# A change to a kernel

A Trainium2 kernel in raw Bass. Each change is traced through the code before it is run; then its result is given, and at the end why.

## The inputs

The reference program's inputs, by name, type and shape:

~~~text
L0_attn_x: float32 [2, 2048, 128]
L0_attn_Wq: float32 [8, 128, 128]
L0_attn_bq: float32 [8, 128]
L0_attn_Wk: float32 [8, 128, 128]
L0_attn_bk: float32 [8, 128]
L0_attn_Wv: float32 [8, 128, 128]
L0_attn_bv: float32 [8, 128]
L0_attn_Wo: float32 [8, 128, 128]
L0_attn_bo: float32 [8, 128]
L0_attn_ln1_s: float32 [8, 128]
L0_attn_ln1_b: float32 [8, 128]
L0_attn_Wf1: float32 [8, 128, 512]
L0_attn_bf1: float32 [8, 512]
L0_attn_Wf2: float32 [8, 512, 128]
L0_attn_bf2: float32 [8, 128]
L0_attn_ln2_s: float32 [8, 128]
L0_attn_ln2_b: float32 [8, 128]
L0_ffn_Wr: float32 [128, 8]
L0_ffn_W1: float32 [8, 128, 512]
L0_ffn_b1: float32 [8, 512]
L0_ffn_W2: float32 [8, 512, 128]
L0_ffn_b2: float32 [8, 128]
~~~

## The kernel

This version passes the check below. Parts that the changes do not touch are left out, as marked.

~~~python
import concourse.bass as bass
from concourse import mybir
from contextlib import ExitStack
L, D, F, E = 8, 128, 512, 8
T, P = 4096, 128
SEQ_TILES = 4
TS = 512
TILES = T // TS
STEPS = L * TILES
TT = T // P
MT = TT + E - 1
MTP = MT + 1
FC = F // P
EPS_LN, EPS_IN, EPS_Z = 1e-6, 1e-5, 1e-6
CQ, CK, CV, CF1 = 0, D, 2 * D, 3 * D
SCOLS = 3 * D + F
CO, CF2, CP = 0, D, D + F
BQ, BK, BV, BO, S1C, B1C, BF2, S2C, B2C, BF1 = range(10)
WCOLS = CP + 9 + FC
PAIRS = MTP // 2
MCOLS = 2 * F + FC
def build(nc, x, spack, wpack, wr, mpack, b2, out):
    f32, f32r, bf16, i32, u32 = mybir.dt.float32, mybir.dt.float32r, mybir.dt.bfloat16, mybir.dt.int32, mybir.dt.uint32
    ALU, ACT, AX = mybir.AluOpType, mybir.ActivationFunctionType, mybir.AxisListType
    ctx = ExitStack()
    with ctx:
        def sb(name, shape, dt=f32):
            return ctx.enter_context(nc.sbuf_tensor(name, shape, dt))
        def sem(name):
            return ctx.enter_context(nc.semaphore(name))
        xs = nc.dram_tensor("moe_in", (MTP * P, D), f32, kind="Internal").ap()
        ys = nc.dram_tensor("moe_out", (MTP * P, D), f32, kind="Internal").ap()
# ... lines 33 to 44 left out
        qz = sb("qz", [P, TILES, TS])
        mq = sb("mq", [P, 4, TS])
        kvz = sb("kvz", [P, 8, TS])
        kz, vz = kvz[:, 0:4, :], kvz[:, 4:8, :]
# ... lines 49 to 63 left out
        kvp = sb("kvp", [P, TILES])
        ks = sb("ks", [P, 2, 6])
        nwo = sb("nwo", [P, 2, D])
        bo2 = sb("bo2", [P, 2])
# ... lines 68 to 101 left out
        my = sb("my", [P, 2, D])
        res = qz[:, 0:4, :].rearrange("p g (a d) -> p g a d", d=D)
        zero = nil[:, 0:TS]
        B = [ctx.enter_context(nc.psum_tensor(f"bank{i}", [P, TS], f32)) for i in range(8)]
        QKV, OB, O2, TOK, HB = B[0:2], B[2], B[3], B[4:6], B[6:8]
        in_x, in_w, in_r = [sem(f"in_x{i}") for i in range(4)], [sem(f"in_w{i}") for i in range(2)], sem("in_r")
        in_s, wh_d, wl_d, xh_d, xl_d, x1h_d, x1l_d = (sem(n) for n in ("in_s", "wh_d", "wl_d", "xh_d", "xl_d", "x1h_d", "x1l_d"))
        consts = sem("consts")
        st0_d, ag0_d, ve0_d, rs0_d, xn_d = sem("st0_d"), sem("ag0_d"), sem("ve0_d"), sem("rs0_d"), sem("xn_d")
        xn_T, xT_d, logits_d, rchain, rexp = sem("xn_T"), sem("xT_d"), sem("logits_d"), sem("rchain"), sem("rexp")
        rdiff, onehot_d, counts_d, slots_d, expid_d = sem("rdiff"), sem("onehot_d"), sem("counts_d"), sem("slots_d"), sem("expid_d")
        zeroed, scattered, gathered = sem("zeroed"), [sem(f"scattered{i}") for i in range(2)], sem("gathered")
        m_w = [sem(f"m_w{i}") for i in range(2)]
        m_T, m_xT, m_f1, m_h, m_f2, m_y, m_st = sem("m_T"), sem("m_xT"), sem("m_f1"), sem("m_h"), sem("m_f2"), sem("m_y"), sem("m_st")
        qkv_mm, qkv_ev, min_d, exp_k, exp_q = (sem(n) for n in ("qkv_mm", "qkv_ev", "min_d", "exp_k", "exp_q"))
        K_d, KV_d, Q_d, cchain, coef_d, nwo_d, bo_mm, bo_d = (sem(n) for n in
            ("K_d", "KV_d", "Q_d", "cchain", "coef_d", "nwo_d", "bo_mm", "bo_d"))
        ln_d, s_d, eq_d = sem("ln_d"), sem("s_d"), sem("eq_d")
        o_mm, o_gelu, h_mm, h_gelu, f2_mm, f2_gelu = (sem(n) for n in ("o_mm", "o_gelu", "h_mm", "h_gelu", "f2_mm", "f2_gelu"))
        y_d, tok_d, bn_d, ag_d, ve_d, rs_d, nrm_d, feat_d, xo_d = ([sem(f"{n}{i}") for i in (1, 2)] for n in
            ("y_d", "tok_d", "bn_d", "ag_d", "ve_d", "rs_d", "nrm_d", "feat_d", "xo_d"))
        fin_T, fin_r1, fin_r2, fin_st = sem("fin_T"), sem("fin_r1"), sem("fin_r2"), [sem(f"fin_st{i}") for i in range(4)]
        block = ctx.enter_context(nc.Block())
        LOOP = range(2, 50)
        PSTEPS = (2, 4, 6, 8, 12, 14)
        PTURN = len(PSTEPS)
        def steps(eng, step, first=-6):
            for j in range(first, LOOP.start):
                step(j, lambda k: 0)
            with eng.Fori(0, len(LOOP) // 16, 1) as turn:
                scaled = {k: eng.snap(turn * int(16 * k)) for k in (0.125, 0.25, PTURN / 16, 1, 1.25, 2, 3, 4, 6, 18)}
                n = scaled.get
                for j in range(LOOP.start, LOOP.start + 16):
                    step(j, n)
            for j in range(LOOP.stop, STEPS + 2):
                step(j, lambda k: 0)
        def ok(i):
            return 0 <= i < STEPS
        def pair(j):
            if j < LOOP.start:
                return None
            if j < LOOP.stop:
                k = (j - LOOP.start) % 16
                return PTURN * ((j - LOOP.start) // 16) + PSTEPS.index(k) if k in PSTEPS else None
            p = PTURN * (len(LOOP) // 16) + (j - LOOP.stop) // 2
            return p if j % 2 == 0 and p < PAIRS else None
        def by_vector(j):
            return j % 2 == 1 or pair(j) is not None
        def bank(a, c):
            return QKV[(3 * a + c) % 2][:, :]
        def tile_of(i):
            return slice(i % TILES * TS, (i % TILES + 1) * TS)
        def lay(i):
            return i // TILES % 2
        def vec(i, c):
            return w[:, lay(i), CP + c:CP + c + 1]
        def seq(i):
            return i // SEQ_TILES % 2
        def nseq(i, n):
            return n(0.25) + i // SEQ_TILES + 1
        def wait_input(eng, a, n):
            if a >= TILES:
                eng.wait_ge(xo_d[1], n(1) + a - TILES + 1)
            else:
                eng.wait_ge(xT_d, a + 1)
            if a >= 1:
                eng.wait_ge(qkv_mm, n(3) + 3 * a)
        def finished(j):
            return {61: (0, 1), 62: (2,), 63: (3, 4), 64: (5,), 65: (6,)}.get(j, ())
        @block.sync
        def _(eng):
# ... lines 173 to 183 left out
            def split_weights(m):
                eng.wait_ge(wl_d, m)
                eng.dma_start(wst[:, :], spack[bass.ds(m, 1), :, :].rearrange("l p c -> p (l c)")).then_inc(in_s, 16)
            def load_experts(row):
                for i in range(2):
                    ex = eng.value_load(exi[0:1, bass.ds(row + i, 1)], min_val=0, max_val=E - 1)
                    eng.dma_start(wm[:, i, :], mpack[bass.ds(ex, 1), :, :].rearrange("e p c -> p (e c)")).then_inc(m_w[i], 16)
                    eng.dma_start(b2r[0:1, i, :], b2[bass.ds(ex, 1), :]).then_inc(m_w[i], 16)
                    eng.dma_start(mx[:, i, :], xs[bass.ds((row + i) * P, P), :]).then_inc(m_w[i], 16)
            def step(j, n):
                if j == 1:
                    eng.wait_ge(expid_d, 1)
                    for half in scattered:
                        eng.wait_ge(half, 16 * TT // 2)
                    load_experts(0)
                if j % TILES == TILES - 1 and 0 < (j + 9) // TILES < L:
                    split_weights(n(0.125) + (j + 9) // TILES)
                if (j + 7) % TILES == 0 and (j + 7) // TILES < L:
                    m = (j + 7) // TILES
                    if m >= 2:
                        eng.wait_ge(xo_d[1], n(1) + j - 1)
                        eng.dma_start(w[:, m % 2, :], wpack[bass.ds(n(0.125) + m, 1), :, :].rearrange("l p c -> p (l c)")).then_inc(in_w[m % 2], 16)
                p = pair(j)
                if p is not None:
                    eng.wait_ge(m_f2, n(PTURN / 16) + p + 1)
                    if p + 1 < PAIRS:
                        load_experts(n(PTURN / 16) * 2 + 2 * (p + 1))
                    eng.wait_ge(m_y, n(PTURN / 16) + p + 1)
                    eng.dma_start(ys[bass.ds((n(PTURN / 16) + p) * (2 * P), 2 * P), :].rearrange("(i p) d -> p i d", i=2), my[:, :, :]).then_inc(m_st, 16)
# ... lines 213 to 220 left out
        def _(eng):
# ... lines 222 to 228 left out
            eng.memset(ones_r[:, :], 1.0).then_inc(consts, 1)
            eng.iota(w8[:, :], [[-1, E]], base=E, channel_multiplier=0, allow_small_or_imprecise_dtypes=True).then_inc(consts, 1)
            eng.iota(tix[:, :], [[1, MTP]], base=0, channel_multiplier=0, allow_small_or_imprecise_dtypes=True).then_inc(consts, 1)
            eng.wait_ge(consts, 10)
            eng.affine_select(out=ident[:, :], in_=ident[:, :], compare_op=ALU.not_equal, fill=1.0,
# ... lines 234 to 236 left out
            def split_weights(a, n):
                eng.wait_ge(in_s, n(2) + 2 * a + 16)
                eng.tensor_tensor(out=wh[:, lay(a), :], in0=wst[:, :], in1=nil[:, :], op=ALU.add).then_inc(wh_d, 1)
                eng.wait_ge(wh_d, n(0.125) + a // TILES + 1)
                eng.tensor_tensor(out=wl[:, lay(a), :], in0=wst[:, :], in1=wh[:, lay(a), :].bitcast(f32), op=ALU.subtract).then_inc(wl_d, 1)
            for c in range(4):
                part = slice(8 * c, 8 * c + 8)
                eng.wait_ge(ag0_d, c + 1)
                eng.tensor_scalar(rs0[:, 0, part], ag0[:, part, 1], EPS_IN, 1.0, ALU.add, ALU.mult).then_inc(ve0_d, 1)
                eng.wait_ge(ve0_d, c + 1)
                eng.tensor_tensor(out=rs0[:, 1, part], in0=rs0[:, 0, part], in1=mhalf[:, part], op=ALU.pow).then_inc(rs0_d, 1)
            split_weights(0, lambda k: 0)
            SCATTER = {-3: (4,), -2: (5, 6), -1: (7, 0), 0: (1, 2), 1: (3,)}
            def scatter(first):
                for t in range(first, first + 4):
                    eng.indirect_dma_start(xs, bass.IndirectOffsetOnAxis(ap=slot[:, t:t + 1], axis=0),
                                           xn[:, t, :], None).then_inc(scattered[t // (TT // 2)], 16)
            def norm_root(g, i, n):
                eng.wait_ge(ag_d[i], n(1) + g + 1)
                eng.tensor_tensor(out=ve[:, i, :], in0=ag[:, i, :, 1], in1=epst[:, :], op=ALU.add).then_inc(ve_d[i], 1)
                eng.wait_ge(ve_d[i], n(1) + g + 1)
                eng.tensor_tensor(out=rstd[:, i, :], in0=ve[:, i, :], in1=mhalf[:, 0:4], op=ALU.pow).then_inc(rs_d[i], 1)
            def gather(j, part):
                if not 57 <= j < 61:
                    return
                if part[0] == 0:
                    eng.wait_ge(m_st, 16 * PAIRS)
                    eng.wait_ge(KV_d, j + 4)
                groups = (*range(4 * (j - 57), 4 * (j - 56)), *range(4 * (j - 53), 4 * (j - 52)))
                for t in (groups[i] for i in part):
                    eng.indirect_dma_start(xg[:, t, :], None, ys,
                                           bass.IndirectOffsetOnAxis(ap=slot[:, t:t + 1], axis=0)).then_inc(gathered, 16)
            def step(j, n):
                a = j + 6
                if ok(j - 2):
                    norm_root(j - 2, 1, n)
                if ok(j):
                    norm_root(j, 0, n)
                if j == -3:
                    eng.wait_ge(slots_d, 1)
                    eng.wait_ge(zeroed, 16 * (MTP * D // TS))
                for q in SCATTER.get(j, ())[1:]:
                    scatter(4 * q)
                gather(j, range(6))
                if ok(a):
                    eng.wait_ge(xh_d, n(1) + a + 1)
                    eng.tensor_tensor(out=xl[:, :], in0=xT[:, tile_of(a)], in1=xh[:, :].bitcast(f32), op=ALU.subtract).then_inc(xl_d, 1)
                if ok(j):
                    eng.wait_ge(x1h_d, n(1) + j + 1)
                    eng.tensor_tensor(out=x1l[:, :], in0=x1[:, j % 2, :], in1=x1h[:, :].bitcast(f32), op=ALU.subtract).then_inc(x1l_d, 1)
                for q in SCATTER.get(j, ())[:1]:
                    scatter(4 * q)
                gather(j, range(6, 8))
                if ok(a + 1) and (a + 1) % TILES == 0:
                    split_weights(a + 1, n)
            steps(eng, step)
        @block.scalar
        def _(eng):
# ... lines 295 to 297 left out
            def probabilities():
                eng.wait_ge(rdiff, 1)
                eng.activation(re[:, :, :].rearrange("p t e -> p (t e)"), rd[:, :, :].rearrange("p t e -> p (t e)"), ACT.Exp).then_inc(rexp, 1)
            def expert_gelus(p, n):
                nc.scalar.preload_act_table_set("gelu_and_others")
                for i in range(2):
                    eng.wait_ge(m_f1, n(PTURN / 16) * 2 + 2 * p + i + 1)
                    for f in range(FC):
                        last = eng.activation(mh[:, i, f, :], HB[i][:, f * P:(f + 1) * P], ACT.Gelu,
                                              bias=wm[:, i, 2 * F + f:2 * F + f + 1])
                    last.then_inc(m_h, 1)
                nc.scalar.preload_act_table_set("gelu_apprx_tanh_and_others")
            def step(j, n):
                if ok(j):
                    if j % SEQ_TILES == 0:
                        eng.wait_ge(bo_d, nseq(j, n))
                    eng.wait_ge(o_mm, n(1) + j + 1)
                    eng.activation(OB[:, :], OB[:, :], ACT.Gelu_apprx_tanh, bias=bo2[:, seq(j):seq(j) + 1]).then_inc(o_gelu, 1)
                v = j + 5
                if ok(v):
                    if v >= 4:
                        eng.wait_ge(KV_d, n(1) + v - 3)
                    eng.wait_ge(qkv_mm, n(3) + 3 * v + 3)
                    eng.wait_ge(qkv_ev, n(3) + 3 * v + 2)
                    eng.activation(vz[:, v % 4, :], QKV[(3 * v + 2) % 2][:, :], ACT.Identity, bias=vec(v, BV)).then_inc(qkv_ev, 1)
                if j == 1:
                    eng.wait_ge(scattered[1], 16 * TT // 2)
                if ok(j - 1):
                    for f in range(FC):
                        eng.wait_ge(h_mm, n(4) + 4 * (j - 1) + f + 1)
                        eng.activation(hb[:, f, :], HB[f % 2][:, :], ACT.Gelu_apprx_tanh, bias=vec(j - 1, BF1 + f)).then_inc(h_gelu, 1)
                if ok(j - 2) and j % 2 == 0:
                    eng.wait_ge(feat_d[1], n(1) + j - 1)
                    eng.activation(xT[:, tile_of(j - 2)], OB[:, :], ACT.Identity, scale=vec(j - 2, S2C), bias=vec(j - 2, B2C)).then_inc(xo_d[1], 1)
                if ok(j + 6) and j % 2 == 0:
                    wait_input(eng, j + 6, n)
                    eng.activation(xh[:, :], xT[:, tile_of(j + 6)], ACT.Copy).then_inc(xh_d, 1)
                if j % 2:
                    window(j, n)
                if pair(j) is not None:
                    expert_gelus(pair(j), n)
                if ok(j - 1):
                    eng.wait_ge(f2_mm, n(1) + j)
                    eng.activation(O2[:, :], O2[:, :], ACT.Gelu_apprx_tanh, bias=vec(j - 1, BF2)).then_inc(f2_gelu, 1)
                if ok(j) and not by_vector(j):
                    eng.wait_ge(feat_d[0], n(1) + j + 1)
                    eng.activation(x1[:, j % 2, :], OB[:, :], ACT.Identity, scale=vec(j, S1C), bias=vec(j, B1C)).then_inc(xo_d[0], 1)
                    eng.wait_ge(xo_d[0], n(1) + j + 1)
                    eng.activation(x1h[:, :], x1[:, j % 2, :], ACT.Copy).then_inc(x1h_d, 1)
                a = j + 6
                if ok(a) and not by_vector(j):
                    if a >= 4:
                        eng.wait_ge(KV_d, n(1) + a - 3)
                        eng.wait_ge(Q_d, n(1) + a - 3)
                    for c, (dst, b) in enumerate(((kz[:, a % 4, :], BK), (qz[:, a % TILES, :], BQ))):
                        eng.wait_ge(qkv_mm, n(3) + 3 * a + c + 1)
                        eng.activation(dst, QKV[(3 * a + c) % 2][:, :], ACT.Identity, bias=vec(a, b)).then_inc(qkv_ev, 1)
            def window(j, n):
                ap = [a for a in (j + 4, j + 5) if ok(a)]
                sp = [g for g in (j + 1, j + 2) if ok(g)]
                if ap or sp:
                    nc.scalar.preload_act_table_set("natural_log_exp_and_others")
                if ap:
                    eng.wait_ge(min_d, n(2) + 2 * ap[-1] + 2)
                for a in ap:
                    eng.activation(mk[:, a % 4, :], mk[:, a % 4, :], ACT.Exp).then_inc(exp_k, 1)
                for a in ap:
                    eng.activation(mq[:, a % 4, :], mq[:, a % 4, :], ACT.Exp).then_inc(exp_q, 1)
                if j == -3:
                    probabilities()
                for g in sp:
                    eng.wait_ge(Q_d, n(1) + g + 1)
                    if g % SEQ_TILES == 0:
                        eng.wait_ge(coef_d, nseq(g, n))
                    eng.activation(sz[:, g % 4, :], qz[:, g % TILES, :], ACT.Ln, scale=ks[:, seq(g), 2:3], bias=one[:, 0:1]).then_inc(ln_d, 1)
                for g in sp:
                    eng.wait_ge(ln_d, n(1) + g + 1)
                    eng.activation(sz[:, g % 4, :], sz[:, g % 4, :], ACT.Exp, scale=-1.0).then_inc(s_d, 1)
                if ap or sp:
                    nc.scalar.preload_act_table_set("gelu_apprx_tanh_and_others")
            steps(eng, step)
        @block.vector
        def _(eng):
            def input_moments(c):
                eng.wait_ge(in_x[c], 16)
                for t in range(8 * c, 8 * c + 8):
                    last = eng.bn_stats(st0[:, t, :], x0[:, t, :])
                last.then_inc(st0_d, 1)
                eng.wait_ge(st0_d, c + 1)
                for t in range(8 * c, 8 * c + 8):
                    last = eng.bn_aggr(ag0[:, t, :], st0[:, t, :])
                last.then_inc(ag0_d, 1)
            def input_scale(c):
                eng.wait_ge(rs0_d, c + 1)
                for t in range(8 * c, 8 * c + 8):
                    eng.tensor_scalar(xn[:, t, :], x0[:, t, :], ag0[:, t, 0:1], rs0[:, 1, t:t + 1],
                                      ALU.subtract, ALU.mult).then_inc(xn_d, 1)
# ... lines 395 to 400 left out
            def link(ins):
                chain[0] += 1
                ins.then_inc(rchain, 1)
                eng.wait_ge(rchain, chain[0])
            lg = B[2][:, 0:TT * E].rearrange("p (t e) -> p t e", e=E)
            def choose():
                eng.wait_ge(logits_d, 1)
                link(eng.tensor_reduce(rmx[:, :], lg, AX.X, ALU.max))
                eng.tensor_tensor(out=rd[:, :, :], in0=lg, in1=rmx[:, :].unsqueeze(2).broadcast_to([P, TT, E]), op=ALU.subtract).then_inc(rdiff, 1)
                eng.wait_ge(rdiff, 1)
                link(eng.tensor_scalar(cand[:, :, :], rd[:, :, :], 0.0, None, ALU.is_ge))
                link(eng.tensor_tensor(out=cand[:, :, :], in0=cand[:, :, :], in1=w8[:, :].unsqueeze(1).broadcast_to([P, TT, E]), op=ALU.mult))
                link(eng.tensor_reduce(cmx[:, :], cand[:, :, :], AX.X, ALU.max))
                link(eng.tensor_tensor(out=oh[:, :, :], in0=cand[:, :, :], in1=cmx[:, :].unsqueeze(2).broadcast_to([P, TT, E]), op=ALU.is_equal))
                eng.tensor_copy(ohb[:, :, :], oh[:, :, :]).then_inc(onehot_d, 1)
            def place():
# ... lines 417 to 419 left out
                for e in range(E):
                    last = eng.tensor_tensor_scan(cum[:, :, e], onest[:, :], tot[:, :, e], 0.0, ALU.mult, ALU.add)
                link(last)
                link(eng.tensor_scalar(ntf[:, 0, :], cum[:, TT - 1, :], float(P - 1), None, ALU.add))
                link(eng.tensor_copy(nti[:, 0, :], ntf[:, 0, :]))
                link(eng.tensor_scalar(nti[:, 1, :], nti[:, 0, :], 7, None, ALU.logical_shift_right))
                link(eng.tensor_copy(ntf[:, 1, :], nti[:, 1, :]))
                link(eng.tensor_tensor_scan(ntf[:, 2, :], onest[:, 0:E], ntf[:, 1, :], 0.0, ALU.mult, ALU.add))
                link(eng.tensor_tensor(out=ntf[:, 3, :], in0=ntf[:, 2, :], in1=ntf[:, 1, :], op=ALU.subtract))
                link(eng.tensor_tensor(out=cum[:, :, :], in0=cum[:, :, :], in1=tot[:, :, :], op=ALU.subtract))
                link(eng.tensor_tensor(out=cum[:, :, :], in0=rank, in1=cum[:, :, :], op=ALU.add))
                link(eng.scalar_tensor_tensor(out=cum[:, :, :], in0=ntf[:, 3, :].unsqueeze(1).broadcast_to([P, TT, E]), scalar=float(P),
                                              in1=cum[:, :, :], op0=ALU.mult, op1=ALU.add))
# ... lines 433 to 435 left out
            def experts_of_tiles():
                link(eng.tensor_scalar(exf[:, :], tix[:, :], 0.0, -1.0, ALU.mult, ALU.add))
                for e in range(E):
                    link(eng.scalar_tensor_tensor(out=exf[:, :], in0=tix[:, :], scalar=ntf[0:1, 3, e:e + 1],
                                                  in1=exf[:, :], op0=ALU.is_ge, op1=ALU.add))
                eng.tensor_copy(exi[:, :], exf[:, :]).then_inc(expid_d, 1)
            def probability():
                eng.wait_ge(rexp, 1)
                link(eng.tensor_reduce(psm[:, :], re[:, :, :], AX.X, ALU.add))
                link(eng.reciprocal(pmax[:, :], psm[:, :]))
            def add(g, i, n):
                if i == 0:
                    eng.wait_ge(o_gelu, n(1) + g + 1)
                    eng.tensor_tensor(out=ybuf[:, 0, :], in0=OB[:, :], in1=xT[:, tile_of(g)], op=ALU.add).then_inc(y_d[0], 1)
                else:
                    eng.wait_ge(f2_gelu, n(1) + g + 1)
                    eng.tensor_tensor(out=ybuf[:, 1, :], in0=O2[:, :], in1=x1[:, g % 2, :], op=ALU.add).then_inc(y_d[1], 1)
            def statistics(g, i, n):
                eng.wait_ge(tok_d[i], n(1) + g + 1)
                for c in range(4):
                    last = eng.bn_stats(st[:, i, c, :], TOK[i][:, c * P:(c + 1) * P])
                last.then_inc(bn_d[i], 1)
            def moments(g, i, n):
                eng.wait_ge(in_x[0], 16)
                eng.wait_ge(bn_d[i], n(1) + g + 1)
                for c in range(4):
                    last = eng.bn_aggr(ag[:, i, c, :], st[:, i, c, :])
                last.then_inc(ag_d[i], 1)
            def scale(g, i, n):
                eng.wait_ge(rs_d[i], n(1) + g + 1)
                for c in range(4):
                    last = eng.tensor_scalar(nbuf[:, i, c * P:(c + 1) * P], TOK[i][:, c * P:(c + 1) * P], ag[:, i, c, 0:1],
                                             rstd[:, i, c:c + 1], ALU.subtract, ALU.mult)
                last.then_inc(nrm_d[i], 1)
            def negatives(a, n):
                eng.wait_ge(qkv_ev, n(3) + 3 * a + 1)
                eng.tensor_scalar(mk[:, a % 4, :], kz[:, a % 4, :], 0.0, None, ALU.min).then_inc(min_d, 1)
                eng.wait_ge(qkv_ev, n(3) + 3 * a + 2)
                eng.tensor_scalar(mq[:, a % 4, :], qz[:, a % TILES, :], 0.0, None, ALU.min).then_inc(min_d, 1)
            def sum_k(a, n):
                eng.wait_ge(exp_k, n(1) + a + 1)
                eng.scalar_tensor_tensor(out=mk[:, a % 4, :], in0=kz[:, a % 4, :], scalar=1.0, in1=mk[:, a % 4, :],
                                         op0=ALU.add, op1=ALU.max, accum_out=kp[:, a % TILES:a % TILES + 1]).then_inc(K_d, 1)
            def sum_kv(a, n):
                eng.wait_ge(K_d, n(1) + a + 1)
                eng.wait_ge(qkv_ev, n(3) + 3 * a + 3)
                eng.scalar_tensor_tensor(out=vz[:, a % 4, :], in0=vz[:, a % 4, :], scalar=1.0, in1=mk[:, a % 4, :],
                                         op0=ALU.mult, op1=ALU.mult, accum_out=kvp[:, a % TILES:a % TILES + 1]).then_inc(KV_d, 1)
            def queries(a, n):
                eng.wait_ge(exp_q, n(1) + a + 1)
                eng.tensor_scalar(mq[:, a % 4, :], mq[:, a % 4, :], -1.0, 1.0, ALU.add, ALU.add).then_inc(eq_d, 1)
                eng.wait_ge(eq_d, n(1) + a + 1)
                eng.scalar_tensor_tensor(out=qz[:, a % TILES, :], in0=qz[:, a % TILES, :], scalar=1.0, in1=mq[:, a % 4, :],
                                         op0=ALU.add, op1=ALU.max).then_inc(Q_d, 1)
            def nth(a, k, n):
                return n(1.25) + 5 * (a // SEQ_TILES) + k
            def whole_sum_k(a, n):
                s, first = seq(a), a % TILES - 3
                eng.wait_ge(K_d, n(1) + a + 1)
                eng.tensor_reduce(ks[:, s, 0:1], kp[:, first:first + 4], AX.X, ALU.add).then_inc(cchain, 1)
                eng.wait_ge(cchain, nth(a, 1, n))
                eng.tensor_scalar(ks[:, s, 2:3], ks[:, s, 0:1], 1.0 / EPS_Z, None, ALU.mult).then_inc(coef_d, 1)
            def alpha(a, n):
                s, first = seq(a), a % TILES - 3
                eng.tensor_scalar(ks[:, s, 3:4], ks[:, s, 0:1], 1e-30, None, ALU.max).then_inc(cchain, 1)
                eng.wait_ge(cchain, nth(a, 2, n))
                eng.reciprocal(ks[:, s, 4:5], ks[:, s, 3:4]).then_inc(cchain, 1)
                eng.wait_ge(KV_d, n(1) + a + 1)
                eng.tensor_reduce(ks[:, s, 1:2], kvp[:, first:first + 4], AX.X, ALU.add).then_inc(cchain, 1)
                eng.wait_ge(cchain, nth(a, 4, n))
                eng.tensor_tensor(out=ks[:, s, 5:6], in0=ks[:, s, 1:2], in1=ks[:, s, 4:5], op=ALU.mult).then_inc(cchain, 1)
                eng.wait_ge(cchain, nth(a, 5, n))
                eng.tensor_scalar(nwo[:, s, :], w[:, lay(a), CO:CO + D], ks[:, s, 5:6], -1.0, ALU.mult, ALU.mult).then_inc(nwo_d, 1)
            def finish(g):
                if g == 0:
                    eng.wait_ge(gathered, 16 * TT)
                eng.wait_ge(fin_T, 4 * (g + 1))
                if g >= 4:
                    eng.wait_ge(fin_st[g % 4], 16)
                eng.tensor_tensor(out=res[:, g % 4, :, :], in0=QKV[g % 2][:, :].rearrange("p (a d) -> p a d", a=4),
                                  in1=x0[:, 4 * g:4 * g + 4, :], op=ALU.add).then_inc(fin_r1, 1)
                eng.wait_ge(fin_r1, g + 1)
                for c in range(4):
                    t = 4 * g + c
                    eng.scalar_tensor_tensor(out=res[:, g % 4, c, :], in0=xg[:, t, :], scalar=pmax[:, t:t + 1],
                                             in1=res[:, g % 4, c, :], op0=ALU.mult, op1=ALU.add).then_inc(fin_r2, 1)
            def step(j, n):
                a, p, g, b = j + 6, pair(j), j + 1, j + 4
                if ok(j) and j % SEQ_TILES == 0:
                    eng.wait_ge(bo_mm, nseq(j, n))
                    eng.tensor_scalar(bo2[:, seq(j):seq(j) + 1], TOK[0][:, 0:1], vec(j, BO), None, ALU.add).then_inc(bo_d, 1)
                if ok(j):
                    add(j, 0, n)
                if ok(j - 2):
                    statistics(j - 2, 1, n)
                if ok(j - 2):
                    moments(j - 2, 1, n)
                if ok(j):
                    statistics(j, 0, n)
                    moments(j, 0, n)
                if pair(j - 1) is not None:
                    d = pair(j - 1)
                    eng.wait_ge(m_f2, n(PTURN / 16) + d + 1)
                    if d >= 1:
                        eng.wait_ge(m_st, n(6) + 16 * d)
                    eng.tensor_copy(my[:, :, :], QKV[a % 2][:, 0:2 * D].rearrange("p (i d) -> p i d", i=2)).then_inc(m_y, 1)
                if ok(j - 2):
                    scale(j - 2, 1, n)
                if p is not None:
                    eng.wait_ge(m_T, n(PTURN / 16) + p + 1)
                    eng.tensor_copy(mxT[:, :, :], QKV[a % 2][:, 0:2 * P].rearrange("p (i t) -> p i t", i=2)).then_inc(m_xT, 1)
                if ok(b) and b % SEQ_TILES == 3:
                    sum_k(b, n)
                    whole_sum_k(b, n)
                if j % 2:
                    if ok(j - 2):
                        eng.wait_ge(feat_d[1], n(1) + j - 1)
                        eng.tensor_scalar(xT[:, tile_of(j - 2)], OB[:, :], vec(j - 2, S2C), vec(j - 2, B2C), ALU.mult, ALU.add).then_inc(xo_d[1], 1)
                    if ok(a):
                        wait_input(eng, a, n)
                        eng.tensor_copy(xh[:, :], xT[:, tile_of(a)]).then_inc(xh_d, 1)
                if ok(j):
                    scale(j, 0, n)
                if ok(b) and j % 2:
                    if b % SEQ_TILES == 3:
                        sum_kv(b, n)
                    else:
                        sum_k(b, n)
                if j % 2 == 0:
                    if ok(b):
                        sum_k(b, n)
                        sum_kv(b, n)
                    for i in (b - 1, b):
                        if ok(i):
                            queries(i, n)
                if ok(j) and by_vector(j):
                    eng.wait_ge(feat_d[0], n(1) + j + 1)
                    eng.tensor_scalar(x1[:, j % 2, :], OB[:, :], vec(j, S1C), vec(j, B1C), ALU.mult, ALU.add).then_inc(xo_d[0], 1)
                    eng.wait_ge(xo_d[0], n(1) + j + 1)
                    eng.tensor_copy(x1h[:, :], x1[:, j % 2, :]).then_inc(x1h_d, 1)
                if ok(a) and by_vector(j):
                    if a >= 4:
                        eng.wait_ge(KV_d, n(1) + a - 3)
                    eng.wait_ge(qkv_ev, n(3) + 3 * a)
                    eng.wait_ge(qkv_mm, n(3) + 3 * a + 1)
                    eng.tensor_scalar(kz[:, a % 4, :], bank(a, 0), vec(a, BK), None, ALU.add).then_inc(qkv_ev, 1)
                if ok(b) and b % SEQ_TILES == 3:
                    alpha(b, n)
                if ok(a) and by_vector(j):
                    eng.wait_ge(qkv_mm, n(3) + 3 * a + 2)
                    eng.tensor_scalar(qz[:, a % TILES, :], bank(a, 1), vec(a, BQ), None, ALU.add).then_inc(qkv_ev, 1)
                if ok(b) and j % 2 and b % SEQ_TILES != 3:
                    sum_kv(b, n)
                if ok(a - 1) and j % 2 == 0 and p is None:
                    negatives(a - 1, n)
                if j == -6:
                    choose()
                if j == -4:
                    place()
                if j == -3:
                    probability()
                if j == -2:
                    experts_of_tiles()
                if ok(j - 1):
                    add(j - 1, 1, n)
                if ok(a - 1) and j % 2 == 0 and p is not None:
                    negatives(a - 1, n)
                if ok(a) and j % 2 == 0:
                    negatives(a, n)
                for i in finished(j):
                    finish(i)
            steps(eng, step)
            finish(TILES - 1)
        @block.tensor
        def _(eng):
            def logits(first, last):
                eng.wait_ge(in_r, 16)
                for t in range(first, last):
                    eng.wait_ge(xT_d, t // 4 + 1)
                    product = eng.matmul(B[2][:, t * E:(t + 1) * E], xT[:, t * P:(t + 1) * P], wrs[:, :], start=True, stop=True)
                if last == TT:
                    product.then_inc(logits_d, 1)
            eng.wait_ge(consts, 12)
# ... lines 619 to 627 left out
            def counts():
                eng.wait_ge(onehot_d, 1)
                ohv = ohb[:, :, :].rearrange("p t e -> p (t e)")
                eng.matmul(B[3][:, 0:TT * E], onesb[:, :], ohv, start=True, stop=True)
                eng.matmul(B[4][:, 0:TT * E], tri[:, :], ohv, start=True, stop=True).then_inc(counts_d, 1)
            def W(i, c, width=D):
                return w[:, lay(i), c:c + width]
            def to_tokens(g, i, n):
                eng.wait_ge(y_d[i], n(1) + g + 1)
                if g >= 1:
                    eng.wait_ge(nrm_d[i], n(1) + g)
                for c in range(4):
                    last = eng.transpose(TOK[i][:, c * P:(c + 1) * P], ybuf[:, i, c * P:(c + 1) * P], ident[:, :])
                last.then_inc(tok_d[i], 1)
            def to_features(g, i, n):
                eng.wait_ge(nrm_d[i], n(1) + g + 1)
                if i == 0 and g >= 2:
                    eng.wait_ge(xo_d[1], n(1) + g - 1)
                if i == 1 and g + 2 >= STEPS:
                    eng.wait_ge(xo_d[0], STEPS)
                    eng.wait_ge(xo_d[1], g)
                for c in range(4):
                    last = eng.transpose(OB[:, c * P:(c + 1) * P], nbuf[:, i, c * P:(c + 1) * P], ident[:, :])
                last.then_inc(feat_d[i], 1)
            def of_upper(out, i, c, high):
                eng.matmul(out, wh[:, lay(i), c:c + P], high, start=True, stop=False)
                eng.matmul(out, wl[:, lay(i), c:c + P], high, start=False, stop=False)
            def of_lower(out, i, c, low):
                return eng.matmul(out, wh[:, lay(i), c:c + P], low, start=False, stop=True)
            def expert_rows(p, a, n):
                for i in range(2):
                    eng.wait_ge(m_w[i], n(18) + 48 * p + 48)
                eng.wait_ge(qkv_ev, n(3) + 3 * a - 1)
                for i in range(2):
                    last = eng.transpose(QKV[a % 2][:, i * P:(i + 1) * P], mx[:, i, :], ident[:, :])
                last.then_inc(m_T, 1)
            def expert_up(p, n):
                eng.wait_ge(m_xT, n(PTURN / 16) + p + 1)
                for i in range(2):
                    for f in range(FC):
                        last = eng.matmul(HB[i][:, f * P:(f + 1) * P], wm[:, i, f * P:(f + 1) * P], mxT[:, i, :],
                                          start=True, stop=True)
                    last.then_inc(m_f1, 1)
            def expert_down(p, a, i, n):
                if i == 0:
                    eng.wait_ge(qkv_ev, n(3) + 3 * a + 2)
                for f in range(FC):
                    eng.matmul(QKV[(a + 1) % 2][:, i * D:(i + 1) * D], mh[:, i, f, :], wm[:, i, F + f * D:F + (f + 1) * D],
                               start=(f == 0), stop=False)
                last = eng.matmul(QKV[(a + 1) % 2][:, i * D:(i + 1) * D], ones_r[:, :], b2r[:, i, :], start=False, stop=True)
                if i == 1:
                    last.then_inc(m_f2, 1)
            def project(a, n):
                if a % TILES == 0:
                    eng.wait_ge(in_w[lay(a)], n(1) + a // (2 * TILES) * 16 + 16)
                    eng.wait_ge(wl_d, n(0.125) + a // TILES + 1)
                eng.wait_ge(xh_d, n(1) + a + 1)
                for c in range(2):
                    if 3 * a + c >= 2:
                        eng.wait_ge(qkv_ev, n(3) + 3 * a + c - 1)
                    of_upper(bank(a, c), a, (CK, CQ)[c], xh[:, :])
            def project_lower(a, n):
                eng.wait_ge(xl_d, n(1) + a + 1)
                for c in range(2):
                    of_lower(bank(a, c), a, (CK, CQ)[c], xl[:, :]).then_inc(qkv_mm, 1)
            def project_v(a, n):
                eng.wait_ge(qkv_ev, n(3) + 3 * a + 1)
                of_upper(bank(a, 2), a, CV, xh[:, :])
                of_lower(bank(a, 2), a, CV, xl[:, :]).then_inc(qkv_mm, 1)
            def hidden(g, f, n):
                for c in (f, f + 1):
                    if 4 * g + c >= 2:
                        eng.wait_ge(h_gelu, n(4) + 4 * g + c - 1)
                    of_upper(HB[c % 2][:, :], g, CF1 + c * P, x1h[:, :])
                if f == 0:
                    eng.wait_ge(x1l_d, n(1) + g + 1)
                for c in (f, f + 1):
                    of_lower(HB[c % 2][:, :], g, CF1 + c * P, x1l[:, :]).then_inc(h_mm, 1)
            def last_transposes(g):
                eng.wait_ge(xo_d[1], STEPS - TILES + g + 1)
                if g < 2:
                    eng.wait_ge(qkv_ev, 3 * STEPS)
                else:
                    eng.wait_ge(fin_r1, g - 1)
                for c in range(4):
                    eng.transpose(QKV[g % 2][:, c * P:(c + 1) * P], xT[:, g * TS + c * P:g * TS + (c + 1) * P], ident[:, :]).then_inc(fin_T, 1)
            def step(j, n):
                a, p, g = j + 6, pair(j), j - 1
                def attend():
                    eng.wait_ge(s_d, n(1) + j + 1)
                    if j % SEQ_TILES == 0:
                        eng.wait_ge(nwo_d, nseq(j, n))
                    if j >= 1:
                        eng.wait_ge(xo_d[0], n(1) + j)
                    eng.matmul(OB[:, :], nwo[:, seq(j), :], sz[:, j % 4, :], start=True, stop=True).then_inc(o_mm, 1)
                if ok(j) and j % SEQ_TILES != 0:
                    attend()
                if ok(a - 1):
                    project_v(a - 1, n)
                if ok(g):
                    eng.wait_ge(x1h_d, n(1) + g + 1)
                    if pair(j - 1) is not None:
                        eng.wait_ge(m_h, n(PTURN / 16) * 2 + 2 * pair(j - 1) + 2)
                    hidden(g, 0, n)
                if ok(j) and j % SEQ_TILES == 0:
                    eng.wait_ge(nwo_d, nseq(j, n))
                    if j >= 1:
                        eng.wait_ge(nrm_d[0], n(1) + j)
                    eng.matmul(TOK[0][:, 0:1], W(j, CO), ks[:, seq(j), 5:6], start=True, stop=True).then_inc(bo_mm, 1)
                    attend()
                if ok(j - 2):
                    to_tokens(j - 2, 1, n)
                if pair(j - 1) is not None:
                    expert_down(pair(j - 1), a - 1, 0, n)
                if ok(j):
                    to_tokens(j, 0, n)
                if ok(g):
                    hidden(g, 2, n)
                if pair(j - 1) is not None:
                    expert_down(pair(j - 1), a - 1, 1, n)
                if p is not None:
                    expert_rows(p, a, n)
                if ok(g) and g >= 1:
                    eng.wait_ge(y_d[1], n(1) + g)
                for f in range(FC):
                    if f == 2:
                        if ok(j - 2):
                            to_features(j - 2, 1, n)
                        if p is not None:
                            if ok(g):
                                eng.wait_ge(h_gelu, n(4) + 4 * g + FC)
                            expert_up(p, n)
                    if ok(g):
                        eng.wait_ge(h_gelu, n(4) + 4 * g + f + 1)
                        last = eng.matmul(O2[:, :], W(g, CF2 + f * D), hb[:, f, :], start=(f == 0), stop=(f == FC - 1))
                        if f == FC - 1:
                            last.then_inc(f2_mm, 1)
                if ok(j) and not j % 2:
                    to_features(j, 0, n)
                if ok(a):
                    if pair(j - 1) is not None:
                        eng.wait_ge(m_y, n(PTURN / 16) + pair(j - 1) + 1)
                    project(a, n)
                if ok(j) and j % 2:
                    to_features(j, 0, n)
                if ok(a):
                    project_lower(a, n)
                if j == -5:
                    counts()
                for i in finished(j):
                    last_transposes(i)
            steps(eng, step)
            last_transposes(TILES - 1)
def kernel(**inputs):
    import numpy as np
    import concourse.bacc as bacc
    from concourse import mybir as mb
    from concourse.bass_utils import run_bass_kernel_spmd as run
    a = {k: np.asarray(v) for k, v in inputs.items()}
    at = {k[8:]: v for k, v in a.items() if k.startswith("L0_attn_")}
    ff = {k[7:]: v for k, v in a.items() if k.startswith("L0_ffn_")}
    vecs = [at[n][:, :, None] for n in ("bq", "bk", "bv", "bo", "ln1_s", "ln1_b", "bf2", "ln2_s", "ln2_b")]
    wf2 = at["Wf2"].reshape(L, FC, P, D).transpose(0, 2, 1, 3).reshape(L, P, FC * D)
    bf1 = at["bf1"].reshape(L, FC, P).transpose(0, 2, 1)
# ... lines 792 to 798 left out
    args = [nc.dram_tensor(n, v.shape, mb.dt.from_np(v.dtype), kind="ExternalInput").ap() for n, v in arrays.items()]
    o = nc.dram_tensor("out", (T, D), mb.dt.float32, kind="ExternalOutput").ap()
    build(nc, *args, o)
    r = run(nc, [arrays], core_ids=[0])
    return r.results[0]["out"].reshape(2, T // 2, D)
~~~

## The check

Each version is built for the chip and then run in the instruction-level simulator with its race detector on. The run must end, and the outputs must be finite and agree with the reference within bounds. A version can fail by a data race, a semaphore race, a deadlock, NaN or inf, wrong values, a read of memory that it has not written, or a refusal by the build. The simulator fills memory that was never written with NaN and refuses most reads of bytes that still belong to an earlier tile.

## Change 1, to the kernel above

~~~diff
--- before.py
+++ after.py
@@ -123,7 +123,7 @@
         fin_T, fin_r1, fin_r2, fin_st = sem("fin_T"), sem("fin_r1"), sem("fin_r2"), [sem(f"fin_st{i}") for i in range(4)]
         block = ctx.enter_context(nc.Block())
         LOOP = range(2, 50)
-        PSTEPS = (2, 4, 6, 8, 12, 14)
+        PSTEPS = (3, 5, 7, 9, 13, 15)
         PTURN = len(PSTEPS)
         def steps(eng, step, first=-6):
             for j in range(first, LOOP.start):
@@ -144,9 +144,9 @@
                 k = (j - LOOP.start) % 16
                 return PTURN * ((j - LOOP.start) // 16) + PSTEPS.index(k) if k in PSTEPS else None
             p = PTURN * (len(LOOP) // 16) + (j - LOOP.stop) // 2
-            return p if j % 2 == 0 and p < PAIRS else None
+            return p if j % 2 and p < PAIRS else None
         def by_vector(j):
-            return j % 2 == 1 or pair(j) is not None
+            return j % 2 == 0 or pair(j) is not None
         def bank(a, c):
             return QKV[(3 * a + c) % 2][:, :]
         def tile_of(i):
@@ -326,13 +326,13 @@
                     for f in range(FC):
                         eng.wait_ge(h_mm, n(4) + 4 * (j - 1) + f + 1)
                         eng.activation(hb[:, f, :], HB[f % 2][:, :], ACT.Gelu_apprx_tanh, bias=vec(j - 1, BF1 + f)).then_inc(h_gelu, 1)
-                if ok(j - 2) and j % 2 == 0:
+                if ok(j - 2) and j % 2:
                     eng.wait_ge(feat_d[1], n(1) + j - 1)
                     eng.activation(xT[:, tile_of(j - 2)], OB[:, :], ACT.Identity, scale=vec(j - 2, S2C), bias=vec(j - 2, B2C)).then_inc(xo_d[1], 1)
-                if ok(j + 6) and j % 2 == 0:
+                if ok(j + 6) and j % 2:
                     wait_input(eng, j + 6, n)
                     eng.activation(xh[:, :], xT[:, tile_of(j + 6)], ACT.Copy).then_inc(xh_d, 1)
-                if j % 2:
+                if j % 2 == 0:
                     window(j, n)
                 if pair(j) is not None:
                     expert_gelus(pair(j), n)
@@ -363,7 +363,7 @@
                     eng.activation(mk[:, a % 4, :], mk[:, a % 4, :], ACT.Exp).then_inc(exp_k, 1)
                 for a in ap:
                     eng.activation(mq[:, a % 4, :], mq[:, a % 4, :], ACT.Exp).then_inc(exp_q, 1)
-                if j == -3:
+                if j == -4:
                     probabilities()
                 for g in sp:
                     eng.wait_ge(Q_d, n(1) + g + 1)
@@ -520,7 +520,8 @@
                     eng.scalar_tensor_tensor(out=res[:, g % 4, c, :], in0=xg[:, t, :], scalar=pmax[:, t:t + 1],
                                              in1=res[:, g % 4, c, :], op0=ALU.mult, op1=ALU.add).then_inc(fin_r2, 1)
             def step(j, n):
-                a, p, g, b = j + 6, pair(j), j + 1, j + 4
+                a, p, b = j + 6, pair(j), j + 4
+                last_pair = ok(b) and b % SEQ_TILES == 2
                 if ok(j) and j % SEQ_TILES == 0:
                     eng.wait_ge(bo_mm, nseq(j, n))
                     eng.tensor_scalar(bo2[:, seq(j):seq(j) + 1], TOK[0][:, 0:1], vec(j, BO), None, ALU.add).then_inc(bo_d, 1)
@@ -544,10 +545,11 @@
                 if p is not None:
                     eng.wait_ge(m_T, n(PTURN / 16) + p + 1)
                     eng.tensor_copy(mxT[:, :, :], QKV[a % 2][:, 0:2 * P].rearrange("p (i t) -> p i t", i=2)).then_inc(m_xT, 1)
-                if ok(b) and b % SEQ_TILES == 3:
+                if last_pair:
                     sum_k(b, n)
-                    whole_sum_k(b, n)
-                if j % 2:
+                    sum_k(b + 1, n)
+                    whole_sum_k(b + 1, n)
+                if j % 2 == 0:
                     if ok(j - 2):
                         eng.wait_ge(feat_d[1], n(1) + j - 1)
                         eng.tensor_scalar(xT[:, tile_of(j - 2)], OB[:, :], vec(j - 2, S2C), vec(j - 2, B2C), ALU.mult, ALU.add).then_inc(xo_d[1], 1)
@@ -556,15 +558,17 @@
                         eng.tensor_copy(xh[:, :], xT[:, tile_of(a)]).then_inc(xh_d, 1)
                 if ok(j):
                     scale(j, 0, n)
-                if ok(b) and j % 2:
+                if ok(b):
                     if b % SEQ_TILES == 3:
+                        sum_kv(b, n)
+                        alpha(b, n)
+                    elif last_pair:
                         sum_kv(b, n)
                     else:
                         sum_k(b, n)
-                if j % 2 == 0:
-                    if ok(b):
-                        sum_k(b, n)
-                        sum_kv(b, n)
+                        if j % 2:
+                            sum_kv(b, n)
+                if j % 2:
                     for i in (b - 1, b):
                         if ok(i):
                             queries(i, n)
@@ -577,16 +581,12 @@
                     if a >= 4:
                         eng.wait_ge(KV_d, n(1) + a - 3)
                     eng.wait_ge(qkv_ev, n(3) + 3 * a)
-                    eng.wait_ge(qkv_mm, n(3) + 3 * a + 1)
-                    eng.tensor_scalar(kz[:, a % 4, :], bank(a, 0), vec(a, BK), None, ALU.add).then_inc(qkv_ev, 1)
-                if ok(b) and b % SEQ_TILES == 3:
-                    alpha(b, n)
-                if ok(a) and by_vector(j):
-                    eng.wait_ge(qkv_mm, n(3) + 3 * a + 2)
-                    eng.tensor_scalar(qz[:, a % TILES, :], bank(a, 1), vec(a, BQ), None, ALU.add).then_inc(qkv_ev, 1)
-                if ok(b) and j % 2 and b % SEQ_TILES != 3:
+                    for c, (dst, v) in enumerate(((kz[:, a % 4, :], BK), (qz[:, a % TILES, :], BQ))):
+                        eng.wait_ge(qkv_mm, n(3) + 3 * a + c + 1)
+                        eng.tensor_scalar(dst, bank(a, c), vec(a, v), None, ALU.add).then_inc(qkv_ev, 1)
+                if ok(b) and j % 2 == 0 and not last_pair:
                     sum_kv(b, n)
-                if ok(a - 1) and j % 2 == 0 and p is None:
+                if ok(a - 1) and j % 2 and p is None:
                     negatives(a - 1, n)
                 if j == -6:
                     choose()
@@ -598,9 +598,9 @@
                     experts_of_tiles()
                 if ok(j - 1):
                     add(j - 1, 1, n)
-                if ok(a - 1) and j % 2 == 0 and p is not None:
+                if ok(a - 1) and j % 2 and p is not None:
                     negatives(a - 1, n)
-                if ok(a) and j % 2 == 0:
+                if ok(a) and j % 2:
                     negatives(a, n)
                 for i in finished(j):
                     finish(i)
@@ -720,7 +720,12 @@
                     if j >= 1:
                         eng.wait_ge(xo_d[0], n(1) + j)
                     eng.matmul(OB[:, :], nwo[:, seq(j), :], sz[:, j % 4, :], start=True, stop=True).then_inc(o_mm, 1)
-                if ok(j) and j % SEQ_TILES != 0:
+                if ok(j) and j % SEQ_TILES == 0:
+                    eng.wait_ge(nwo_d, nseq(j, n))
+                    if j >= 1:
+                        eng.wait_ge(nrm_d[0], n(1) + j)
+                    eng.matmul(TOK[0][:, 0:1], W(j, CO), ks[:, seq(j), 5:6], start=True, stop=True).then_inc(bo_mm, 1)
+                if ok(j):
                     attend()
                 if ok(a - 1):
                     project_v(a - 1, n)
@@ -729,12 +734,6 @@
                     if pair(j - 1) is not None:
                         eng.wait_ge(m_h, n(PTURN / 16) * 2 + 2 * pair(j - 1) + 2)
                     hidden(g, 0, n)
-                if ok(j) and j % SEQ_TILES == 0:
-                    eng.wait_ge(nwo_d, nseq(j, n))
-                    if j >= 1:
-                        eng.wait_ge(nrm_d[0], n(1) + j)
-                    eng.matmul(TOK[0][:, 0:1], W(j, CO), ks[:, seq(j), 5:6], start=True, stop=True).then_inc(bo_mm, 1)
-                    attend()
                 if ok(j - 2):
                     to_tokens(j - 2, 1, n)
                 if pair(j - 1) is not None:
@@ -762,13 +761,13 @@
                         last = eng.matmul(O2[:, :], W(g, CF2 + f * D), hb[:, f, :], start=(f == 0), stop=(f == FC - 1))
                         if f == FC - 1:
                             last.then_inc(f2_mm, 1)
-                if ok(j) and not j % 2:
+                if ok(j) and j % 2:
                     to_features(j, 0, n)
                 if ok(a):
                     if pair(j - 1) is not None:
                         eng.wait_ge(m_y, n(PTURN / 16) + pair(j - 1) + 1)
                     project(a, n)
-                if ok(j) and j % 2:
+                if ok(j) and j % 2 == 0:
                     to_features(j, 0, n)
                 if ok(a):
                     project_lower(a, n)
~~~

### Trace

1. The hunks, in order.
- `PSTEPS` becomes (3, 5, 7, 9, 13, 15). It indexes `pair`, and so `m_w`, `m_T`, `m_f1`, `m_h`, `m_f2`, `m_y`, `m_st`.
- `pair` tail: odd j. `by_vector`: even j or a pair step.
- Scalar: `xo_d[1]` and `xh_d` work moves to odd j, `window` to even j, `probabilities` to -4.
- Vector `step`: `last_pair`, `sum_k` twice then `whole_sum_k`; conversion of `xT`/`xh` moves to even j.
- Vector: `sum_kv`, `alpha`, `queries`, K/Q evacuation and `negatives` are reordered (`kp`, `kvp`, `ks`, `kz`, `qz`, `mk`, `mq`).
- Tensor: the `bo_mm` matmul and `attend` move to the head of the step (banks TOK[0], OB); `to_features(j, 0)` swaps parity.

2. Pair numbering. MTP = 40, so `PAIRS` = 20. Loop steps j = 5, 7, 9, 11, 15, 17 give p = 0..5, then +6 per turn, with `turn` 0..2, so 18 pairs. The tail: j = 51 gives (51-50)//2 = 0, p = 18; j = 53 gives p = 19. The count of pair starts closes at 20.

3. Window against `negatives`. At even j, `window(j)` waits `min_d` at 2*(j+5)+2. At step j-1 (odd) the vector issues `negatives` for j+4 and j+5. The last one brings `min_d` to 2*(j+5)+2. For j = -4 these are a = 0, 1, `min_d` 4. Closed by `if ok(a) and j % 2: negatives(a, n)`.

4. K sums. At j = -2, b = 2: `sum_k(2)`, `sum_k(3)`, `whole_sum_k(3)`; `window(-2)` supplied `exp_k` for 2 and 3 before its Ln. At j = -1, b = 3: `sum_kv(3)`, `alpha(3)`. `kp` columns 0..3 all exist by `wait_ge(K_d, n(1) + a + 1)` with a = 3. For b = 0 and 1, `sum_k` runs in the `else` branch, and `sum_kv(0)` follows later in step -4 through `j % 2 == 0 and not last_pair`. Each tile is summed exactly once, in order. `window(-2)` needs `Q_d` 1, supplied by `queries` at step -3, and `coef_d` 1 from step -2. No cycle results, since `whole_sum_k` needs only `exp_k`, issued ahead of that Ln.

5. `probabilities` at -4 waits `rdiff`, incremented by `choose` in vector step -6; `probability` at -3 waits `rexp`. This closes.

6. The `bo_mm` matmul at the head of step 0 needs `nwo_d` 1 from `alpha(3)` in step -1. For j = 4 it also waits `nrm_d[0]` 4, from step 3. The vector then reads TOK[0] after `bo_mm`. Ordered.

7. Evacuation of K and Q: `wait_ge(qkv_ev, 3a)` precedes the vector's increments, and the scalar V waits `qkv_ev` at 3v+2. The increments stay in a single order, so no wait there can be met by the wrong engine.

8. The half-pair that follows each start. `expert_down`, the `my` copy and the `m_h` wait hang on `pair(j - 1) is not None`. Does every start have its successor inside the emitted body? The body is `for j in range(LOOP.start, LOOP.start + 16)`, that is j = 2..17. Starts at 5, 7, 9, 11, 15 have successors 6, 8, 10, 12, 16. The start at j = 17 has its successor at j = 18, which is the body's j = 2 on the next turn. There `pair(1)` returns None by `if j < LOOP.start: return None`. So body step 2 emits no second half. Formerly the last start was j = 16 with successor 17, inside the body.

9. Counts. Turn 0 yields `m_f2` = 5. Sync at body j = 17 waits `m_f2` ≥ 6 before `load_experts` for pair 6. On turn 1, step 18, the tensor omits that `expert_down`. At body j = 5 (pair 6) the tensor waits `m_w[i]` ≥ 288 + 48 = 336, while pairs 0..5 loaded only 6 × 48 = 288. The load sits behind the sync wait, and the next `m_f2` increment sits behind the tensor wait. A circular wait, on every schedule, at absolute step 21.

10. Is anything broken before step 21? At step 18 the wait `eng.wait_ge(m_h, ...)` before `hidden(g, 0, n)` is missing too. In step 17 `expert_up` writes HB[0] and HB[1], and the scalar's `expert_gelus(5)` reads them and signals only through `m_h`. In step 18 `hidden(17, 0)` writes HB[0] and HB[1].

11. Do the remaining tensor waits order that write behind the Gelu reads?
- `h_gelu` ≥ 67 and 68: increments of g = 16, issued by the scalar in step 17 before `expert_gelus`.
- `x1h_d` ≥ 18: made by the vector in step 17, because `pair(17)` sets `by_vector`; its feeds are `feat_d[0]`, `rs_d[0]`, `exp_q` for tiles 20 and 21 from `window(16)`, none behind the Gelus.
- `attend`: `s_d` ≥ 19 from `window(16)`, `xo_d[0]` ≥ 18 from the vector.
- `project_v(23)`: `qkv_ev` ≥ 70, which is K of tile 23 by the vector after V of tile 22; the scalar issues that V before `expert_gelus`.
- Tail of step 17: `xl_d` ≥ 24 follows the scalar `xh` copy, also before the Gelus.
No path passes the Gelus. The first scalar work behind them is `f2_gelu` of 16, which vector `add(16, 1)` awaits only after `x1h_d`.

12. So a TensorE write to HB and a ScalarE read of the same banks are unordered at step 18, three steps before the hang. The Trainium skill's PSUM page says two engines on one bank and quadrant at once raise a collision. The missing order holds for any timing, although actual overlap depends on speed.

13. Weighing. Both faults have one cause: the pair start at k = 15 whose second half lies across the back edge. The unordered HB access comes first, at the start of turn 1; the permanent wait on `m_f2`/`m_w` follows at step 21. A detector that judges ordering should report the HB access first; if it needs real overlap, the hang is what would appear. The forecast is a data race, with deadlock the close alternative.

Verdict before the run: it fails with a data race (chance of passing: 2 in 100).

### Result

The version failed with a data race.

~~~text
PsumBankConflict: PSUM bank conflict (core 0): PE WRITE(bank6) and the earlier Activation READ(bank6) both use PSUM bank 6, partitions 0-31, and nothing orders them: the earlier instruction is Activation instruction #298 and engine PE is only synchronized with Activation instructions through #294.
Prior Instruction I-2317 : ACT Activation out=[dt.float32@mh_set+384:[[1024, 128], [1, 128]]] in=[dt.float32@bank6_set+384:[[512, 128], [1, 128]], dt.float32@wm_set+1027:[[2056, 128], [1, 1]], 1, 0] func=ActivationFunctionType.Gelu  update:S[m_h]++1
Current Instruction I-5547 :  PE Matmult wait:S[h_gelu]>=R[PE_tmp_5544] out=[dt.float32@bank6_set:[[512, 128], [1, 512]]] in=[dt.float32r@x1h_set:[[512, 128], [1, 512]], dt.float32r@wh_set+384:[[1792, 128], [1, 128]]] start_tensor_calc=True stop_tensor_calc=False tile_size=(128, 128) tile_position=(0, 0) 
~~~

## Trying a fix

Steps 8 and 10 to 12 found this: the bank6 read is `expert_gelus(5)`, which updates `m_h`; the PE write is step 18's `hidden`, lacking that wait. Every start needs its successor inside the body. Moving `PSTEPS` one earlier, not later, keeps odd starts and ends at k = 13.

~~~diff
--- before.py
+++ after.py
@@ -124,5 +124,5 @@
         block = ctx.enter_context(nc.Block())
         LOOP = range(2, 50)
-        PSTEPS = (3, 5, 7, 9, 13, 15)
+        PSTEPS = (1, 3, 5, 7, 11, 13)
         PTURN = len(PSTEPS)
         def steps(eng, step, first=-6):
~~~

Starts become j = 3, 5, 7, 9, 13, 15 with successors through 16, so `pair(j - 1)` emits every `m_h` wait, `expert_down` and `my` copy. Six starts per turn leave the counts at 18 plus the tail's 2. The first start now comes two steps after `load_experts(0)`, which `m_w` covers. Residues of j modulo 8 with a start are unchanged. The remaining risk lies in turns 1 and 2 and the tail, which the first fault hid. Chance of passing: 89 in 100.

The patched version passed the check.

The run confirms the race gone, and nothing else failed through the later turns and the tail; the patched version was not run on a chip. The patch cures the fault without a new wait in the code: the `m_h` wait already written is emitted again for the sixth start. It gives up only the later placement: loop starts fall one step before the original ones. "Every start" is too wide: tail starts 51 and 53 have successors in the unrolled tail. No other place needs mending.

## Why change 1 failed

The rule that decides: an engine's access to a PSUM bank and quadrant must be ordered after another engine's earlier access there. It comes from the check's message and the Trainium skill's PSUM page. Before the change, the last loop start was body step 16, so its second half stood in step 17 of the same body, with the `m_h` wait.

A chip would be harmed too: the bank can collide or feed wrong Gelu inputs, and the dropped `expert_down` leaves `m_f2` short whatever the timing.

The trace in hindsight. The forecast was right, by the right cause. Step 8 decided it, with steps 10 to 12 following the missing `m_h` wait to HB. The numbers recount: `h_gelu` 67 and 68 for the race, `m_w` 288 against 336 for the hang.

The result settles the doubt in step 13: the checker judged ordering and reported the bank before any hang. The hang of step 9 was never reached in a run. The patched version lacks its condition, since each loop start there has its second half in the same body. Its pass also covers, as a whole, the reordering closed in steps 3 to 7.

To carry over. When work split over steps j and j+1 is rescheduled inside a hardware loop whose body is traced once, check that the last start's second half still falls inside the body or is otherwise emitted after the back edge, because a build-time test of j-1 at the first body step sees the prologue.
